# Re-timed software pipeline of a cross-attention kernel: value evacuation one trip later, softmax steps and denominator sums moved, next batch's work spread over the result loop

A Trainium2 kernel in Tile, reviewed for correctness before it was run.

## The reference

~~~python
import numpy as np
import jax
import jax.numpy as jnp
def _softmax(x, axis=-1):
    return jax.nn.softmax(x, axis=axis)
def _gelu(x):
    return jax.nn.gelu(x, approximate=True)
def _silu(x):
    return jax.nn.silu(x)
def _sigmoid(x):
    return jax.nn.sigmoid(x)
def _layernorm(x, axis=-1, eps=1e-05):
    m = jnp.mean(x, axis=axis, keepdims=True)
    v = jnp.var(x, axis=axis, keepdims=True)
    return (x - m) / jnp.sqrt(v + eps)
def _scatter_add(tgt, idx, src, axis=0):
    return tgt.at[idx].add(src)
def _segment_sum(src, seg, n):
    return jax.ops.segment_sum(src, seg, n)
kernel_name = 'mk_xattn_seq_d1_seqx_r2_d3dc25'
def setup_inputs(seed: int=0):
    np.random.seed(seed)
    _w = jnp.asarray
    def _rec_inputs():
        import jax
        import jax.numpy as jnp
        _rk = jax.random.key(seed)
        x = -0.0003929 + 0.9999 * jax.random.normal(jax.random.fold_in(_rk, 1), (8, 512, 1024), jnp.float32)
        _lenS = 512 - jax.random.randint(jax.random.fold_in(_rk, 7), (8,), 0, max(1, 512 // 4) + 1, jnp.int32)
        _lenS2 = 512 - jax.random.randint(jax.random.fold_in(_rk, 8), (8,), 0, max(1, 512 // 4) + 1, jnp.int32)
        _ctx_2048P = jax.random.normal(jax.random.fold_in(_rk, 11), (8, 16, 1024), jnp.float32)
        _ctx_2048c = jax.random.dirichlet(jax.random.fold_in(_rk, 511), 0.3 * jnp.ones((16,), jnp.float32), (8, 512))
        _ctx_2048t = jnp.einsum('bsk,bkd->bsd', _ctx_2048c, _ctx_2048P)
        _ctx_2048t = _ctx_2048t * jax.lax.rsqrt(jnp.mean(jnp.square(_ctx_2048t)) + 1e-12) * 0.953939
        ctx_2048 = 2.81802e-05 + 1.00001 * (_ctx_2048t + 0.3 * jax.random.normal(jax.random.fold_in(_rk, 611), (8, 512, 1024), jnp.float32))
        return (x, ctx_2048)
    x, ctx_2048 = _rec_inputs()
    def _L0_xattn_setup():
        import jax, jax.numpy as jnp
        import numpy as np
        B, C1, C2, N = (8, 512, 512, 1024)
        D = C2 // 8
        key = jax.random.key(seed)
        ks = jax.random.split(key, 8)
        s1 = 1.0 / np.sqrt(C1)
        s2 = 1.0 / np.sqrt(C2)
        return {'x1': jax.random.normal(ks[0], (B, C1, N), jnp.float32), 'x2': jax.random.normal(ks[1], (B, C2, N), jnp.float32), 'Wq': jax.random.uniform(ks[2], (D, C1), jnp.float32, -s1, s1), 'bq': jax.random.uniform(ks[3], (D,), jnp.float32, -s1, s1), 'Wk': jax.random.uniform(ks[4], (D, C2), jnp.float32, -s2, s2), 'bk': jax.random.uniform(ks[5], (D,), jnp.float32, -s2, s2), 'Wv': jax.random.uniform(ks[6], (C1, C2), jnp.float32, -s2, s2), 'bv': jax.random.uniform(ks[7], (C1,), jnp.float32, -s2, s2)}
    _L0_xattn_all = _L0_xattn_setup()
    _L0_xattn_in = {k: v for k, v in _L0_xattn_all.items() if k in ('Wq', 'bq', 'Wk', 'bk', 'Wv', 'bv')}
    del _L0_xattn_all
    return {'x': x, 'ctx_2048': ctx_2048, 'L0_xattn_Wq': _L0_xattn_in['Wq'], 'L0_xattn_bq': _L0_xattn_in['bq'], 'L0_xattn_Wk': _L0_xattn_in['Wk'], 'L0_xattn_bk': _L0_xattn_in['bk'], 'L0_xattn_Wv': _L0_xattn_in['Wv'], 'L0_xattn_bv': _L0_xattn_in['bv']}
def reference(x, ctx_2048, L0_xattn_Wq, L0_xattn_bq, L0_xattn_Wk, L0_xattn_bk, L0_xattn_Wv, L0_xattn_bv):
    import jax
    import jax.numpy as jnp
    def _L0_xattn_ref(x1, x2, Wq, bq, Wk, bk, Wv, bv):
        import jax, jax.numpy as jnp
        import numpy as np
        B, C1, C2, N = (8, 512, 512, 1024)
        D = C2 // 8
        q = jnp.einsum('bcn,dc->bnd', x1, Wq) + bq
        k = jnp.einsum('bcn,dc->bdn', x2, Wk) + bk[:, None]
        v = jnp.einsum('bcn,dc->bdn', x2, Wv) + bv[:, None]
        attn = jax.nn.softmax(jnp.einsum('bnd,bdm->bnm', q, k), axis=2)
        attn_out = jnp.einsum('bcm,bnm->bcn', v, attn)
        return attn_out + x1
    x = _L0_xattn_ref(x, ctx_2048, L0_xattn_Wq, L0_xattn_bq, L0_xattn_Wk, L0_xattn_bk, L0_xattn_Wv, L0_xattn_bv)
    return x
_drawn_inputs = setup_inputs
def setup_inputs(seed=0):
    import zlib
    import numpy as np
    out = dict(_drawn_inputs(seed))
    spreads = {}
    factors = {'L0_xattn_bq': 2.746, 'L0_xattn_bk': 8.0}
    for name, (base, spread) in spreads.items():
        noise = np.random.default_rng([zlib.crc32(name.encode()), seed]).standard_normal(out[name].shape)
        drawn = base * np.exp(spread * noise) if base else spread * noise
        out[name] = jnp.asarray(drawn.astype(out[name].dtype))
    for name, factor in factors.items():
        out[name] = (out[name] * factor).astype(out[name].dtype)
    return out
~~~

## The kernel before

This version passed the check below.

~~~python
from contextlib import ExitStack
import concourse.bass as bass
import concourse.tile as tile
from concourse import mybir
from concourse.bass import ts
from concourse.bass_isa import ReduceOp
from concourse._compat import with_exitstack
F32 = mybir.dt.float32
FR = mybir.dt.float32r
AF = mybir.ActivationFunctionType
ALU = mybir.AluOpType
AX = mybir.AxisListType
T = 4096.0
SPLIT = 1.0 - 2.0**-13
@with_exitstack
def kernel_body(
    ctx: ExitStack,
    tc: tile.TileContext,
    x1: bass.AP,
    x1T: bass.AP,
    x2: bass.AP,
    wqk: bass.AP,
    bqk: bass.AP,
    wvT: bass.AP,
    bv: bass.AP,
    outT: bass.AP,
):
    nc = tc.nc
    P = 128
    B, C, N = x1.shape
    D = wqk.shape[3]
    CT = C // P
    MT = N // P
    H = 512
    QN = 256
    lo, hi = slice(0, D), slice(D, 2 * D)
    const = ctx.enter_context(tc.tile_pool(name="const", bufs=1))
    sb = ctx.enter_context(tc.tile_pool(name="sb", bufs=1))
    dram = ctx.enter_context(tc.tile_pool(name="dram", bufs=2, space=bass.MemoryType.DRAM))
    ps_a = ctx.enter_context(tc.tile_pool(name="ps_a", bufs=3, space=bass.MemoryType.PSUM))
    ps_s = ctx.enter_context(tc.tile_pool(name="ps_s", bufs=1, space=bass.MemoryType.PSUM))
    wqk_sb = const.tile([P, 2, CT, D], F32, name="wqk_sb")
    bqk_sb = const.tile([P, 2], F32, name="bqk_sb")
    seed = const.tile([P, C], F32, name="bv_seed")
    w = {k: const.tile([P, CT, C], FR, name=f"w{k}") for k in "hld"}
    class Batch:
        def __init__(self, b):
            self.b = b
            self.x, self.c, self.v, self.raw, self.top = {}, {}, {}, {}, {}
            self.e, self.es, self.den, self.r, self.mx = {}, {}, {}, {}, {}
            self.X, self.Y, self.y, self.v4 = {}, {}, {}, {}
            self.xq = lambda h, c: self.x[h][:, c, :]
    def f32(t):
        return t.bitcast(F32)
    def load_x(s, x, *halves):
        for h in halves:
            s.x[h] = sb.tile([P, CT, H], F32, tag="x", name=f"x{s.b}_{x.tensor.name}_{h}", bufs=2)
            nc.sync.dma_start(s.x[h], x[s.b].rearrange("(t p) n -> p t n", p=P)[:, :, ts(h, H)])
    def project(s, which, x):
        ps = ps_s.tile([P, 2, H], F32, tag="sc", name=f"ps_{'qk'[which]}_{s.b}")[:, 0, :]
        for c in range(CT):
            for h, r in ((0, lo), (1, hi)):
                nc.tensor.matmul(
                    ps[r, :], wqk_sb[:, which, c, :], x(h, c), start=(c == 0), stop=(c == CT - 1)
                )
        return ps
    def queries(s):
        ps = project(s, 0, s.xq)
        s.q = sb.tile([P, N], F32, tag="q", name=f"q_{s.b}")
        for h, r in ((0, lo), (1, hi)):
            nc.scalar.activation(s.q[r, ts(h, H)], ps[r, :], AF.Identity, bias=bqk_sb[r, 0:1])
        for h, r, o in ((0, lo, hi), (1, hi, lo)):
            nc.sync.dma_start(s.q[o, ts(h, H)], s.q[r, ts(h, H)])
    def keys(s):
        ps = project(s, 1, lambda h, c: s.x[h][:, c, :])
        s.k = sb.tile([P, H], F32, tag="k", name=f"k_{s.b}")
        nc.scalar.activation(s.k, ps, AF.Identity, bias=bqk_sb[:, 1:2])
    def scores(s, Q, part):
        if part == 0:
            s.raw[Q] = sb.tile([P, MT, QN], F32, tag="raw", name=f"e_{s.b}_{Q}", bufs=3)
        ps = ps_s.tile([P, 2, H], F32, tag="sc", name=f"ps_s_{s.b}_{Q}_{part}")
        for z in range(2):
            i = 2 * part + z
            for g, r in ((0, lo), (1, hi)):
                nc.tensor.matmul(
                    ps[:, g, ts(z, QN)], s.k[r, ts(i, P)], s.q[r, ts(Q, QN)], start=True, stop=True,
                    skip_group_check=True,
                )
        to = s.raw[Q].rearrange("p (g i) n -> p g i n", g=2)[:, :, 2 * part : 2 * part + 2, :]
        nc.scalar.copy(to, ps.rearrange("p g (i n) -> p g i n", i=2))
    def highest(s, Q):
        r = s.raw[Q]
        f = sb.tile([P, 4, QN], F32, tag="fold", name=f"max_{s.b}_{Q}")
        nc.vector.tensor_tensor(f, r[:, 0:4, :], r[:, 4:8, :], ALU.max)
        nc.vector.tensor_tensor(f[:, 0:2, :], f[:, 0:2, :], f[:, 2:4, :], ALU.max)
        nc.vector.tensor_tensor(f[:, 0, :], f[:, 0, :], f[:, 1, :], ALU.max)
        s.top[Q] = sb.tile([P, QN], F32, tag="top", name=f"top_{s.b}_{Q}", bufs=2)
        nc.gpsimd.partition_all_reduce(s.top[Q], f[:, 0, :], P, ReduceOp.max)
    def unit(s, u):
        return s.raw[u // 2][:, :, ts(u % 2, P)]
    def lower(s, u):
        e = unit(s, u)
        top = s.top[u // 2][:, ts(u % 2, P)].unsqueeze(1).to_broadcast([P, MT, P])
        nc.vector.tensor_tensor(e, e, top, ALU.subtract)
    def exponential(s, u):
        e = unit(s, u)
        nc.scalar.activation(e, e, AF.Exp)
    def half_of(k, shape, name):
        return sb.tile(shape, FR, tag=f"k{k}", name=f"k{k}_{name}", bufs=5)
    def high(s, u):
        e = unit(s, u)
        s.e[u] = {"h": half_of("h", [P, MT, P], f"e{s.b}_{u}")}
        nc.scalar.activation(s.e[u]["h"], e, AF.Copy, scale=SPLIT)
    def rests(s, u):
        e, k = unit(s, u), s.e[u]
        k["l"] = half_of("l", [P, MT, P], f"e{s.b}_{u}")
        k["d"] = half_of("d", [P, MT, P], f"e{s.b}_{u}")
        nc.vector.tensor_tensor(k["l"], e, f32(k["h"]), ALU.subtract)
        nc.vector.scalar_tensor_tensor(k["d"], f32(k["l"]), -T, f32(k["h"]), ALU.mult, ALU.add)
    def begin_sum(s, Q):
        s.es[Q] = sb.tile([P, 4, QN], F32, tag="es", name=f"es_{s.b}_{Q}")
        nc.scalar.copy(s.es[Q], s.raw[Q][:, 0:4, :])
        nc.gpsimd.dma_start(s.es[Q], s.raw[Q][:, 4:8, :], accum_op=ALU.add)
    def total(s, Q):
        den = sb.tile([P, 4 * QN], F32, tag="den", name=f"den_{s.b}_{Q}")
        nc.gpsimd.partition_all_reduce(den, s.es[Q].rearrange("p g n -> p (g n)"), P, ReduceOp.add)
        row = dram.tile([1, 4 * QN], F32, tag="row", name=f"row_{s.b}_{Q}")
        nc.gpsimd.dma_start(row, den[0:1, :])
        few = sb.tile([P, 2, 4], F32, tag="few", name=f"few_{s.b}_{Q}", bufs=2)
        with nc.allow_non_contiguous_dma(reason="one row to a column"):
            for t in range(2):
                nc.gpsimd.dma_start(few[:, t, :], row.rearrange("o (g t p) -> t p (o g)", g=4, t=2)[t])
        s.den[Q] = few
    def shares(s, Q):
        r = sb.tile([P, 3, 2], F32, tag="r", name=f"r_{s.b}_{Q}", bufs=2)
        nc.vector.tensor_reduce(r[:, 0, :], s.den[Q], axis=AX.X, op=ALU.add)
        nc.vector.reciprocal(r[:, 0, :], r[:, 0, :])
        nc.vector.tensor_scalar_mul(r[:, 1, :], r[:, 0, :], 1.0 + 1.0 / T)
        nc.vector.tensor_scalar_mul(r[:, 2, :], r[:, 0, :], 1.0 / T)
        s.r[Q] = r
    def chunk(s, k):
        src = s.x[k // 2][:, :, ts(k % 2, QN)]
        p = {z: half_of(z, [P, CT, QN], f"x{s.b}_{k}") for z in "hld"}
        nc.scalar.activation(p["h"], src, AF.Copy, scale=SPLIT)
        s.c[k] = p
        def rest():
            nc.vector.tensor_tensor(p["l"], src, f32(p["h"]), ALU.subtract)
            nc.vector.scalar_tensor_tensor(p["d"], f32(p["l"]), -T, f32(p["h"]), ALU.mult, ALU.add)
        return rest
    def seed_x(s, j):
        s.X[j] = ps_a.tile([P, C], F32, tag="X", name=f"ps_vX_{s.b}_{j}")
        nc.scalar.copy(s.X[j], seed)
    def values(s, j):
        k, cols = s.c[j // 2], ts(j % 2, P)
        s.Y[j] = ps_a.tile([P, C], F32, tag="Y", name=f"ps_vY_{s.b}_{j}")
        for z, ps in (("d", s.Y[j]), ("h", s.X[j]), ("l", s.X[j])):
            for c in range(CT):
                nc.tensor.matmul(
                    ps, k[z][:, c, cols], w[z][:, c, :], start=(z == "d" and c == 0),
                    stop=(z != "h" and c == CT - 1), skip_group_check=True,
                )
        s.y[j] = sb.tile([P, C], F32, tag="y", name=f"vy_{s.b}_{j}", bufs=2)
        nc.scalar.copy(s.y[j], s.Y[j])
    def take_values(s, j):
        if j % 2 == 0:
            s.v4[j // 2] = sb.tile([P, 2, C], F32, tag="v4", name=f"v4_{s.b}_{j // 2}")
        nc.vector.scalar_tensor_tensor(s.v4[j // 2][:, j % 2, :], s.X[j], T + 1.0, s.y[j], ALU.mult, ALU.subtract)
    def high_values(s, p):
        s.v[p] = {z: sb.tile([P, 2, C], FR, tag=f"v{z}{p}", name=f"v{z}_{s.b}_{p}") for z in "hld"}
        nc.scalar.activation(s.v[p]["h"], s.v4[p], AF.Copy, scale=SPLIT / T)
    def rest_values(s, p):
        v = s.v[p]
        nc.vector.scalar_tensor_tensor(v["l"], f32(v["h"]), -T, s.v4[p], ALU.mult, ALU.add)
        nc.vector.tensor_tensor(v["d"], f32(v["h"]), f32(v["l"]), ALU.subtract)
    def results(s, u, hook=None):
        e = s.e[u]
        X = ps_a.tile([P, C], F32, tag="X", name=f"ps_oX_{s.b}_{u}")
        Y = ps_a.tile([P, C], F32, tag="Y", name=f"ps_oY_{s.b}_{u}")
        for m in range(MT):
            v = s.v[m // 2]
            for z, ps in (("d", Y), ("h", X), ("l", X)):
                nc.tensor.matmul(
                    ps, e[z][:, m, :], v[z][:, m % 2, :], start=(m == 0 and z != "l"),
                    stop=(m == MT - 1 and z != "h"), skip_group_check=True,
                )
            if m == MT // 2 - 1 and hook:
                hook()
        s.X[u], s.Y[u] = X, Y
    def take_results(s, u):
        r = s.r[u // 2]
        y = sb.tile([P, C], F32, tag="y", name=f"oy_{s.b}_{u}", bufs=2)
        nc.scalar.activation(y, s.Y[u], AF.Identity, scale=r[:, 2, u % 2 : u % 2 + 1])
        o = sb.tile([P, C], F32, tag="o", name=f"o_{s.b}_{u}", bufs=4)
        nc.vector.scalar_tensor_tensor(o, s.X[u], r[:, 1, u % 2 : u % 2 + 1], y, ALU.mult, ALU.subtract)
        nc.gpsimd.dma_start(o, x1T[s.b, ts(u, P), :], accum_op=ALU.add)
        nc.sync.dma_start(outT[s.b, ts(u, P), :], o)
    def split_weights():
        raw = sb.tile([P, CT, C], F32, tag="raw", name="w_raw", bufs=3)
        big = sb.tile([P, CT, C], F32, tag="raw", name="w_big", bufs=3)
        nc.sync.dma_start(raw, wvT)
        yield
        for z in (slice(0, 2), slice(2, 4)):
            nc.scalar.activation(w["h"][:, z], raw[:, z], AF.Copy, scale=SPLIT)
            nc.scalar.mul(big[:, z], raw[:, z], T)
            nc.vector.scalar_tensor_tensor(w["l"][:, z], f32(w["h"][:, z]), -T, big[:, z], ALU.mult, ALU.add)
            nc.vector.tensor_tensor(w["d"][:, z], f32(w["h"][:, z]), f32(w["l"][:, z]), ALU.subtract)
    def head(s):
        nc.scalar.dma_start(wqk_sb, wqk)
        nc.gpsimd.dma_start(bqk_sb, bqk)
        nc.gpsimd.dma_start(seed, bv.broadcast_to([P, C]))
        load_x(s, x2, 0, 1)
        weights = split_weights()
        next(weights)
        x1_sb = {}
        for h in range(2):
            for z in range(2):
                x1_sb[h, z] = t = sb.tile([P, 2, H], F32, tag=f"v{'hl'[z]}{2 + h}", name=f"x1_head_{h}{z}")
                nc.sync.dma_start(
                    t, x1[s.b, 2 * z * P : 2 * (z + 1) * P, ts(h, H)].rearrange("(t p) n -> p t n", p=P)
                )
        warm = const.tile([P, C], F32, name="warm")
        nc.vector.memset(warm, 0.0)
        for i in range(3):
            ps = ps_a.tile([P, C], F32, tag="X", name=f"ps_warm{i}")
            nc.tensor.matmul(ps, warm[:, 0:P], warm, start=True, stop=True)
        nc.scalar.activation(warm[:, 0:1], warm[:, 0:1], AF.Exp)
        rest = chunk(s, 0)
        rest()
        keys(s)
        for _ in weights:
            pass
        nc.scalar.mul(seed, seed, T / (T + 1.0))
        seed_x(s, 0)
        seed_x(s, 1)
        for k in (1, 2, 3):
            chunk(s, k)()
        s.xq = lambda h, c: x1_sb[h, c // 2][:, c % 2, :]
    def first_values(s, n):
        for j in range(MT):
            values(s, j)
            if j + 2 < MT:
                seed_x(s, j + 2)
            take_values(s, j)
            if j % 2:
                high_values(s, j // 2)
            if j == 2:
                queries(s)
            if j == 3:
                scores(s, 0, 0)
                scores(s, 0, 1)
                highest(s, 0)
            if j == 4:
                lower(s, 0)
                exponential(s, 0)
                high(s, 0)
                scores(s, 1, 0)
            if j == 5:
                lower(s, 1)
                exponential(s, 1)
                high(s, 1)
                rests(s, 0)
                scores(s, 1, 1)
                begin_sum(s, 0)
                load_x(n, x1, 0, 1)
            if j == 6:
                scores(s, 2, 0)
                highest(s, 1)
                rests(s, 1)
                total(s, 0)
            if j % 2:
                rest_values(s, j // 2)
        lower(s, 2)
        exponential(s, 2)
        high(s, 2)
    def later_values(s, n):
        rests(s, 0)
        for j in range(MT):
            values(s, j)
            if j in (2, 4):
                scores(s, 1, j // 2 - 1)
            if j == 6:
                scores(s, 2, 0)
            if j + 2 < MT:
                seed_x(s, j + 2)
            if j == 0:
                rest = chunk(s, 2)
            if j == 1:
                lower(s, 1)
                exponential(s, 1)
                high(s, 1)
            take_values(s, j)
            if j % 2:
                high_values(s, j // 2)
            if j == 0:
                rest()
            if j == 2:
                rest = chunk(s, 3)
                rest()
                begin_sum(s, 0)
            if j == 3:
                rests(s, 1)
            if j == 4:
                highest(s, 1)
                if n:
                    load_x(n, x1, 0, 1)
            if j == 5:
                lower(s, 2)
                exponential(s, 2)
                high(s, 2)
                total(s, 0)
            if j % 2:
                rest_values(s, j // 2)
    def all_results(s, n):
        for u in range(MT):
            hook = {0: lambda: scores(s, 2, 1), 1: lambda: scores(s, 3, 0), 2: lambda: scores(s, 3, 1)}
            if n:
                hook |= {3: lambda: queries(n), 5: lambda: keys(n), 6: lambda: scores(n, 0, 0), 7: lambda: scores(n, 0, 1)}
            results(s, u, hook.get(u))
            if u % 2 == 1 and u < 7:
                total(s, u // 2 + 1)
            if n and u == 3:
                load_x(n, x2, 0, 1)
            if u:
                take_results(s, u - 1)
            if n and u == 7:
                seed_x(n, 0)
                seed_x(n, 1)
            if n and u in (5, 6):
                rest = chunk(n, u - 5)
            if u + 2 < MT:
                rests(s, u + 2)
            if u in (0, 2):
                highest(s, u // 2 + 2)
            if u + 3 < MT:
                lower(s, u + 3)
                exponential(s, u + 3)
                high(s, u + 3)
                if u % 2 == 0:
                    begin_sum(s, u // 2 + 1)
            if n and u in (5, 6):
                rest()
            if u % 2 == 0:
                shares(s, u // 2)
        if n:
            highest(n, 0)
            lower(n, 0)
            exponential(n, 0)
            high(n, 0)
        take_results(s, MT - 1)
    states = [Batch(b) for b in range(B)] + [None]
    with tc.manual_schedule():
        head(states[0])
        for b in range(B):
            s, n = states[b : b + 2]
            (later_values if b else first_values)(s, n)
            all_results(s, n)
_OUT = (8, 1024, 512)
def kernel(x, ctx_2048, L0_xattn_Wq, L0_xattn_bq, L0_xattn_Wk, L0_xattn_bk, L0_xattn_Wv, L0_xattn_bv):
    import numpy as _np
    import concourse.bacc as _bacc
    import concourse.tile as _tile
    from concourse.bass_utils import run_bass_kernel_spmd as _run
    laid = {
        "x1": _np.asarray(x),
        "x1T": _np.asarray(x).transpose(0, 2, 1),
        "x2": _np.asarray(ctx_2048),
        "wqk": _np.stack([_np.asarray(L0_xattn_Wq), _np.asarray(L0_xattn_Wk)]).reshape(2, 64, 4, 128).transpose(3, 0, 2, 1),
        "bqk": _np.stack([_np.asarray(L0_xattn_bq), _np.asarray(L0_xattn_bk)] * 2).reshape(2, 2, 64).transpose(0, 2, 1).reshape(128, 2),
        "wvT": _np.asarray(L0_xattn_Wv).reshape(512, 4, 128).transpose(2, 1, 0),
        "bv": _np.asarray(L0_xattn_bv).reshape(1, 512),
    }
    nc = _bacc.Bacc("TRN2", target_bir_lowering=False, num_devices=1, dynamic_dma_scratch_size=8192)
    arrays, args = {}, []
    for name, a in laid.items():
        a = _np.ascontiguousarray(a)
        arrays[f"in_{name}_dram"] = a
        args.append(nc.dram_tensor(f"in_{name}_dram", a.shape, mybir.dt.from_np(a.dtype), kind="ExternalInput").ap())
    args.append(nc.dram_tensor("out_0_dram", _OUT, F32, kind="ExternalOutput").ap())
    with _tile.TileContext(nc) as tc:
        kernel_body(tc, *args)
    r = _run(nc, [arrays], core_ids=[0])
    return r.results[0]["out_0_dram"].transpose(0, 2, 1)
~~~

## The change

The change aims to keep TensorE fed by moving evacuations and softmax work away from the points where matmuls wait for them. In later batches each value tile is evacuated one trip after its matmuls, and the last result of the previous batch is taken during the next batch's first trip. The next batch's queries, keys and first two score blocks are spread over the result loop through per-`m` hooks, and its four chunks are issued in the loop body, at u=4 to u=7. The small denominator transfers move from the GpSimd queue to the sync queue.

~~~diff
--- before.py
+++ after.py
@@ -124,13 +124,13 @@
     def total(s, Q):
         den = sb.tile([P, 4 * QN], F32, tag="den", name=f"den_{s.b}_{Q}")
         nc.gpsimd.partition_all_reduce(den, s.es[Q].rearrange("p g n -> p (g n)"), P, ReduceOp.add)
         row = dram.tile([1, 4 * QN], F32, tag="row", name=f"row_{s.b}_{Q}")
-        nc.gpsimd.dma_start(row, den[0:1, :])
+        nc.sync.dma_start(row, den[0:1, :])
         few = sb.tile([P, 2, 4], F32, tag="few", name=f"few_{s.b}_{Q}", bufs=2)
         with nc.allow_non_contiguous_dma(reason="one row to a column"):
             for t in range(2):
-                nc.gpsimd.dma_start(few[:, t, :], row.rearrange("o (g t p) -> t p (o g)", g=4, t=2)[t])
+                nc.sync.dma_start(few[:, t, :], row.rearrange("o (g t p) -> t p (o g)", g=4, t=2)[t])
         s.den[Q] = few
     def shares(s, Q):
         r = sb.tile([P, 3, 2], F32, tag="r", name=f"r_{s.b}_{Q}", bufs=2)
         nc.vector.tensor_reduce(r[:, 0, :], s.den[Q], axis=AX.X, op=ALU.add)
@@ -158,11 +158,11 @@
                 nc.tensor.matmul(
                     ps, k[z][:, c, cols], w[z][:, c, :], start=(z == "d" and c == 0),
                     stop=(z != "h" and c == CT - 1), skip_group_check=True,
                 )
+    def take_values(s, j):
         s.y[j] = sb.tile([P, C], F32, tag="y", name=f"vy_{s.b}_{j}", bufs=2)
         nc.scalar.copy(s.y[j], s.Y[j])
-    def take_values(s, j):
         if j % 2 == 0:
             s.v4[j // 2] = sb.tile([P, 2, C], F32, tag="v4", name=f"v4_{s.b}_{j // 2}")
         nc.vector.scalar_tensor_tensor(s.v4[j // 2][:, j % 2, :], s.X[j], T + 1.0, s.y[j], ALU.mult, ALU.subtract)
     def high_values(s, p):
@@ -171,9 +171,9 @@
     def rest_values(s, p):
         v = s.v[p]
         nc.vector.scalar_tensor_tensor(v["l"], f32(v["h"]), -T, s.v4[p], ALU.mult, ALU.add)
         nc.vector.tensor_tensor(v["d"], f32(v["h"]), f32(v["l"]), ALU.subtract)
-    def results(s, u, hook=None):
+    def results(s, u, hooks=None):
         e = s.e[u]
         X = ps_a.tile([P, C], F32, tag="X", name=f"ps_oX_{s.b}_{u}")
         Y = ps_a.tile([P, C], F32, tag="Y", name=f"ps_oY_{s.b}_{u}")
         for m in range(MT):
@@ -182,10 +182,10 @@
                 nc.tensor.matmul(
                     ps, e[z][:, m, :], v[z][:, m % 2, :], start=(m == 0 and z != "l"),
                     stop=(m == MT - 1 and z != "h"), skip_group_check=True,
                 )
-            if m == MT // 2 - 1 and hook:
-                hook()
+            if hooks and m in hooks:
+                hooks[m]()
         s.X[u], s.Y[u] = X, Y
     def take_results(s, u):
         r = s.r[u // 2]
         y = sb.tile([P, C], F32, tag="y", name=f"oy_{s.b}_{u}", bufs=2)
@@ -234,8 +234,11 @@
         seed_x(s, 1)
         for k in (1, 2, 3):
             chunk(s, k)()
         s.xq = lambda h, c: x1_sb[h, c // 2][:, c % 2, :]
+    def soften(s, u):
+        lower(s, u)
+        exponential(s, u)
     def first_values(s, n):
         for j in range(MT):
             values(s, j)
             if j + 2 < MT:
@@ -249,15 +252,13 @@
                 scores(s, 0, 0)
                 scores(s, 0, 1)
                 highest(s, 0)
             if j == 4:
-                lower(s, 0)
-                exponential(s, 0)
+                soften(s, 0)
                 high(s, 0)
                 scores(s, 1, 0)
             if j == 5:
-                lower(s, 1)
-                exponential(s, 1)
+                soften(s, 1)
                 high(s, 1)
                 rests(s, 0)
                 scores(s, 1, 1)
                 begin_sum(s, 0)
@@ -265,95 +266,109 @@
             if j == 6:
                 scores(s, 2, 0)
                 highest(s, 1)
                 rests(s, 1)
-                total(s, 0)
+            if j == 7:
+                soften(s, 2)
+                high(s, 2)
+                soften(s, 3)
+                begin_sum(s, 1)
+                scores(s, 2, 1)
+                highest(s, 2)
             if j % 2:
                 rest_values(s, j // 2)
-        lower(s, 2)
-        exponential(s, 2)
-        high(s, 2)
-    def later_values(s, n):
-        rests(s, 0)
+        total(s, 0)
+    def later_values(s, n, p):
         for j in range(MT):
             values(s, j)
-            if j in (2, 4):
-                scores(s, 1, j // 2 - 1)
-            if j == 6:
-                scores(s, 2, 0)
+            if j in (3, 5):
+                scores(s, 2, j // 2 - 1)
+            if j == 0:
+                take_results(p, MT - 1)
+                if n:
+                    load_x(n, x1, 0, 1)
+                soften(s, 1)
+                highest(s, 1)
+            else:
+                take_values(s, j - 1)
             if j + 2 < MT:
                 seed_x(s, j + 2)
-            if j == 0:
-                rest = chunk(s, 2)
+            if j in (3, 5, 7):
+                high_values(s, j // 2 - 1)
             if j == 1:
-                lower(s, 1)
-                exponential(s, 1)
+                high(s, 0)
+                begin_sum(s, 0)
+            if j == 2:
+                rests(s, 0)
                 high(s, 1)
-            take_values(s, j)
-            if j % 2:
-                high_values(s, j // 2)
-            if j == 0:
-                rest()
-            if j == 2:
-                rest = chunk(s, 3)
-                rest()
-                begin_sum(s, 0)
-            if j == 3:
+                soften(s, 2)
+            if j in (3, 5, 7):
+                rest_values(s, j // 2 - 1)
+            if j == 4:
                 rests(s, 1)
-            if j == 4:
-                highest(s, 1)
-                if n:
-                    load_x(n, x1, 0, 1)
-            if j == 5:
-                lower(s, 2)
-                exponential(s, 2)
+                soften(s, 3)
                 high(s, 2)
                 total(s, 0)
-            if j % 2:
-                rest_values(s, j // 2)
+            if j == 5:
+                begin_sum(s, 1)
+            if j == 6:
+                highest(s, 2)
+        take_values(s, MT - 1)
+        high_values(s, 3)
+        rest_values(s, 3)
     def all_results(s, n):
         for u in range(MT):
-            hook = {0: lambda: scores(s, 2, 1), 1: lambda: scores(s, 3, 0), 2: lambda: scores(s, 3, 1)}
+            hooks = {0: {1: lambda: scores(s, 3, 0)}, 1: {3: lambda: scores(s, 3, 1)}}.get(u, {})
             if n:
-                hook |= {3: lambda: queries(n), 5: lambda: keys(n), 6: lambda: scores(n, 0, 0), 7: lambda: scores(n, 0, 1)}
-            results(s, u, hook.get(u))
+                hooks |= {
+                    0: {5: lambda: queries(n)},
+                    4: {3: lambda: keys(n)},
+                    5: {1: lambda: scores(n, 0, 0), 5: lambda: scores(n, 0, 1)},
+                    6: {3: lambda: scores(n, 1, 0)},
+                    7: {1: lambda: scores(n, 1, 1)},
+                }.get(u, {})
+            if u + 4 < MT:
+                lower(s, u + 4)
+            results(s, u, hooks)
+            if n and u == 0:
+                load_x(n, x2, 0, 1)
             if u % 2 == 1 and u < 7:
                 total(s, u // 2 + 1)
-            if n and u == 3:
-                load_x(n, x2, 0, 1)
             if u:
                 take_results(s, u - 1)
+            if 0 < u + 3 < MT:
+                high(s, u + 3)
+            if u + 4 < MT:
+                exponential(s, u + 4)
+            if n and u >= 4:
+                rest = chunk(n, u - 4)
+            if u + 2 < MT:
+                rests(s, u + 2)
+            if n and u >= 4:
+                rest()
+            if u == 1:
+                highest(s, 3)
+            if n and u == 6:
+                highest(n, 0)
             if n and u == 7:
                 seed_x(n, 0)
                 seed_x(n, 1)
-            if n and u in (5, 6):
-                rest = chunk(n, u - 5)
-            if u + 2 < MT:
-                rests(s, u + 2)
-            if u in (0, 2):
-                highest(s, u // 2 + 2)
-            if u + 3 < MT:
-                lower(s, u + 3)
-                exponential(s, u + 3)
-                high(s, u + 3)
-                if u % 2 == 0:
-                    begin_sum(s, u // 2 + 1)
-            if n and u in (5, 6):
-                rest()
+                soften(n, 0)
+            if u in (1, 3):
+                begin_sum(s, u // 2 + 2)
             if u % 2 == 0:
                 shares(s, u // 2)
-        if n:
-            highest(n, 0)
-            lower(n, 0)
-            exponential(n, 0)
-            high(n, 0)
-        take_results(s, MT - 1)
+        if not n:
+            take_results(s, MT - 1)
     states = [Batch(b) for b in range(B)] + [None]
     with tc.manual_schedule():
         head(states[0])
         for b in range(B):
             s, n = states[b : b + 2]
-            (later_values if b else first_values)(s, n)
+            if b:
+                later_values(s, n, states[b - 1])
+            else:
+                first_values(s, n)
             all_results(s, n)
 _OUT = (8, 1024, 512)
 def kernel(x, ctx_2048, L0_xattn_Wq, L0_xattn_bq, L0_xattn_Wk, L0_xattn_bk, L0_xattn_Wv, L0_xattn_bv):
     import numpy as _np
~~~

## The check

The check is the build for the chip, then a run in the instruction-level simulator with its race detector on. The run must end, and the outputs must be finite and agree with the reference within bounds. The ways it can end:

A. it passes
B. a data race: two accesses to the same memory (SBUF, PSUM or DRAM) that nothing orders, a PSUM bank conflict among them
C. a semaphore race: a wait that different increments can meet, or an increment or clear that is not ordered with a wait and can change what the wait sees
D. deadlock or hang: instructions wait on each other for ever, whether the build finds the cycle, the simulator stops, or the run times out
E. NaN or inf turns up in an output or on the way
F. wrong values: finite, but they differ from the reference by more than the check allows
G. a read of memory that was never written or still holds another tile's data, or an access out of bounds
H. the build refuses the kernel: no space, an operand or instruction that the hardware rules do not allow, or a check of the builder such as low-precision accumulation
I. the chip stops the program with an error

## The review, before the run

The whole body runs under `with tc.manual_schedule():`, so each engine is taken to execute in code order. A tile gets its slot at its first write, once every accessor of the slot's previous tile is done. The main risk is therefore a first write placed ahead of the old tile's last read. No tile shape or `bufs` value changed.

**Tags that hold up**
- `kh`/`kl`/`kd` (5 slots): the result loop peaks at four live, e5, e6, e7 and c0 at u=4. In `later_values`, `high(s, 0)` makes five. `high(s, 1)` at j=2 takes c0's slot after `values(1)`, and `high(s, 2)` at j=4 takes c1's after `values(3)`.
- `raw` (3): `scores(s, 3, 0)` at u=0 needs raw 0, whose last reader `rests(s, 1)` ran at j=6 or j=4. The next batch's blocks at u=5, u=6 and j=3 also find their slots drained.
- `top` (2): `highest(s, 2)` follows `soften(s, 1)`, and `highest(s, 3)` follows `soften(s, 3)`.
- `x` (2): `queries(n)` at u=0 precedes `load_x(n, x2, 0, 1)`. All four chunks finish by u=7, before the next x1 load.
- PSUM: 3 X + 3 Y + 2 `sc` = 8 banks. `take_results(p, MT - 1)` precedes `seed_x(s, 2)`, so X never needs a fourth bank.
- `row` to `few`: both are now sync DMAs. The Trainium skill's DMA page says one queue does not order a write and a later read. The DRAM tile's tracked dependency supplies the wait.
- Numerics: expressions and accumulation flags are unchanged. Each `begin_sum` follows both exponentials of its block.

**`es`, one slot, first batch**
- `begin_sum(s, 0)` runs at j=5 and `begin_sum(s, 1)` at j=7. `total(s, 0)` now stands after the loop; previously it was at j=6.
- `nc.scalar.copy(s.es[Q], ...)` for Q=1 needs the slot of es 0. That slot is released only after the `partition_all_reduce` in `total(s, 0)`.
- On GpSimd, the accumulating DMA of `begin_sum(s, 1)` stands ahead of that reduction and needs the blocked copy.
- A second chain closes even if DMA issue is ordered separately. The ScalarE copy in `scores(s, 2, 1)` sits behind the blocked copy. `highest(s, 2)` needs that copy, and its GpSimd reduction precedes the one in `total(s, 0)`.
- Later batches alternate correctly: sum 0 at j=1, total 0 at j=4, sum 1 at j=5, total 1 at u=1.

**`v4`, one slot, every later batch**
- `take_values(s, j - 1)` at j=1 and j=2 fills v4 pair 0. At j=3 it runs for index 2 and makes the first write to pair 1.
- Only afterwards in j=3 come `high_values(s, j // 2 - 1)` and `rest_values(s, j // 2 - 1)` for pair 0, which read the old tile.
- VectorE's `scalar_tensor_tensor` into pair 1 waits for the release of pair 0. That release needs VectorE's `rest_values(s, 0)`, which is queued behind it. The cycle lies within one engine.
- The same inversion recurs at j=5 and j=7. In `first_values` the order is sound, because `rest_values` at odd j precedes the next even `take_values`.

There is little room to add a slot: the tags total about 214 KiB of 216 KiB after the 8 KiB DMA scratch.

The order of `es` and `v4` deserves the least trust. If the scheduler were free to pull ready work forward, both inversions would dissolve and the kernel would probably pass. The name of the mode and the hand-placed hooks speak against that freedom. If a slot were instead handed over early, the late reads would hit another tile's bytes.

A 13%, B 2%, C 1%, D 75%, E 1%, F 2%, G 4%, H 2%, I 0%.

Forecast: D

## The result

The version deadlocked.

~~~text
DeadlockException: Deadlock detected!
Tile ps_s_0_3_0_440 (needed by I-441, InstMatmult from kernel.py::85) is waiting for a slot of tag 'sc' of pool 'ps_s' (bufs=1); all of that tag's slots are held by ps_s_0_2_1_409.
Tile es_0_1_406 (needed by I-407, InstTensorCopy from kernel.py::122) is waiting for a slot of tag 'es' of pool 'sb' (bufs=1); all of that tag's slots are held by es_0_0_337.
If the tiles on a line above must be live at the same time, raise bufs= for their tag or give some of them another tag.
  line 394, in kernel: with _tile.TileContext(nc) as tc:
~~~

## The repair

A later version passed the same check. Against the failing version:

~~~diff
--- before.py
+++ after.py
@@ -271,12 +271,12 @@
                 soften(s, 2)
                 high(s, 2)
                 soften(s, 3)
+                total(s, 0)
                 begin_sum(s, 1)
                 scores(s, 2, 1)
                 highest(s, 2)
             if j % 2:
                 rest_values(s, j // 2)
-        total(s, 0)
     def later_values(s, n, p):
         for j in range(MT):
             values(s, j)
@@ -292,7 +292,7 @@
                 take_values(s, j - 1)
             if j + 2 < MT:
                 seed_x(s, j + 2)
-            if j in (3, 5, 7):
+            if j in (2, 4, 6):
                 high_values(s, j // 2 - 1)
             if j == 1:
                 high(s, 0)
@@ -301,7 +301,7 @@
                 rests(s, 0)
                 high(s, 1)
                 soften(s, 2)
-            if j in (3, 5, 7):
+            if j in (2, 4, 6):
                 rest_values(s, j // 2 - 1)
             if j == 4:
                 rests(s, 1)
@@ -317,10 +317,10 @@
         rest_values(s, 3)
     def all_results(s, n):
         for u in range(MT):
-            hooks = {0: {1: lambda: scores(s, 3, 0)}, 1: {3: lambda: scores(s, 3, 1)}}.get(u, {})
+            hooks = {0: {0: lambda: scores(s, 3, 0), 5: lambda: scores(s, 3, 1)}}.get(u, {})
             if n:
                 hooks |= {
-                    0: {5: lambda: queries(n)},
+                    1: {1: lambda: queries(n)},
                     4: {3: lambda: keys(n)},
                     5: {1: lambda: scores(n, 0, 0), 5: lambda: scores(n, 0, 1)},
                     6: {3: lambda: scores(n, 1, 0)},
@@ -329,7 +329,7 @@
             if u + 4 < MT:
                 lower(s, u + 4)
             results(s, u, hooks)
-            if n and u == 0:
+            if n and u == 1:
                 load_x(n, x2, 0, 1)
             if u % 2 == 1 and u < 7:
                 total(s, u // 2 + 1)
@@ -339,13 +339,11 @@
                 high(s, u + 3)
             if u + 4 < MT:
                 exponential(s, u + 4)
-            if n and u >= 4:
-                rest = chunk(n, u - 4)
             if u + 2 < MT:
                 rests(s, u + 2)
             if n and u >= 4:
-                rest()
-            if u == 1:
+                chunk(n, u - 4)()
+            if u == 0:
                 highest(s, 3)
             if n and u == 6:
                 highest(n, 0)
~~~

## Which parts matter

Each of these was run through the same check:

- the repair without its part at lines 342 to 348 (from `if n and u >= 4:`) of the failing version: passed the check
- the repair without its part at lines 295 to 304 (from `if j in (3, 5, 7):`) of the failing version: deadlocked ("DeadlockException: Deadlock detected! / Tile ps_vX_1_5_986 (needed by I-987, InstTensorCopy from kernel.py::152) is waiting for a slot of tag 'X' of pool 'ps_a' (bufs=3); all of that tag's slots are held by ps_vX_1_2_910, ps_vX_1_3_929, ps_vX_1_4_952. / Tile v4_1_1_984 (needed by I-985, InstTensorScalarPtr from kernel.py::167) is waiting for a slot of tag 'v4' of pool 'sb' (bufs=1); all of that tag's slots are held by v4_1_0_927.")
- the repair without its part at lines 320 to 323 (from `hooks = {0: {1: lambda: scores(s, 3, 0)}, 1: {3: lambda: scores(s, 3, `) of the failing version: deadlocked ("DeadlockException: Deadlock detected! / Tile q_1_467 (needed by I-468, InstActivation from kernel.py::71) is waiting for a slot of tag 'q' of pool 'sb' (bufs=1); all of that tag's slots are held by q_0_223. / Tile ps_s_0_3_1_511 (needed by I-512, InstMatmult from kernel.py::85) is waiting for a slot of tag 'sc' of pool 'ps_s' (bufs=1); all of that tag's slots are held by ps_q_1_458.")
- the repair without its part at lines 332 to 332 (from `if n and u == 0:`) of the failing version: gave wrong values ("output 0 (8, 512, 1024): relative error 5.062e-01 (under 2e-2 is asked for); farthest at (4, 13, 829): -2.928737163543701 for 2.48051118850708")
- only the part of the repair at lines 274 to 274 (from `begin_sum(s, 1)`) of the failing version: deadlocked, as before
- only the part of the repair at lines 295 to 304 (from `if j in (3, 5, 7):`) of the failing version: deadlocked, as before

## Why

The fault is the order of statements around single-slot tags. A new tile's first write stands ahead of the old tile's last read, on queues that `tc.manual_schedule()` keeps in code order.

**The printed deadlock (`es`, bufs=1, batch 0).**
1. In `first_values`, `begin_sum(s, 0)` at j=5 writes es 0. The last access to es 0 is the `partition_all_reduce` in `total(s, 0)`. The change moved that call from j=6 to after the loop.
2. At j=7 `begin_sum(s, 1)`, which the change moved there from u=0 of the result loop, issues `nc.scalar.copy(s.es[Q], ...)` for es 1. This is I-407. It waits for es 0's slot.
3. Behind it in code order come the GpSimd accumulating DMA of the same `begin_sum`, then `scores(s, 2, 1)`, then `highest(s, 2)`. The DMA needs the blocked copy.
4. `scores(s, 2, 1)` ends in a ScalarE copy queued behind I-407. `highest(s, 2)` reads what that copy writes, and its GpSimd reduction stands ahead of the one in `total(s, 0)`.
5. So the reduction that would free es 0 waits, through GpSimd and ScalarE, on I-407.

The `sc` line is a consequence. `scores(s, 3, 0)`, at u=0 and m=1, needs the slot of `ps_s_0_2_1_409`, whose draining copy is the one stuck behind I-407. The tool prints the waiters and holders. The GpSimd leg is read from the code.

**Two more inversions lie behind it in code order.**
- `v4` (bufs=1), every later batch. `take_values(s, 2)` at j=3 first-writes pair 1 before `high_values` and `rest_values` of pair 0 in the same trip. Without the part at lines 295 to 304 the build stops at `v4_1_1_984` against `v4_1_0_927`. The X line there follows from it: `seed_x(s, 5)` needs the slot of X 2, which the blocked `take_values(s, 2)` reads.
- `q` and `sc` (bufs=1). `queries(n)` at u=0, m=5 first-writes the new q, while `scores(s, 3, 1)` at u=1, m=3 still reads the old one. That later matmul needs the `sc` slot held by the queries' PSUM tile, which the blocked activation and the second one queued behind it drain. Without the part at lines 320 to 323 the build stops on exactly this pair.

**What the repair does.** Each move puts the last reader ahead of the next first write, so these are cures.
- `total(s, 0)` now precedes `begin_sum(s, 1)`.
- `high_values` and `rest_values` run at j=2, 4, 6, right after the pair's second half is taken.
- Both halves of `scores(s, 3, ...)` run at u=0, and `queries(n)` at u=1.

The move of `load_x(n, x2, 0, 1)` to u=1 cures no deadlock. It accompanies the move of `queries(n)`: `load_x` rebinds `s.x`, so queries issued after it project x2. Leaving it out gave wrong values. In the failing version `queries(n)` still came first.

The part at lines 342 to 348, covering the chunk order and `highest(s, 3)`, is not needed. The repair passed without it. The transfers moved to `nc.sync` and `soften` stand unchanged in the passing version, so they are not the cause.

**Not settled.** No run leaves out only the move of `total(s, 0)`. The run with only line 274 "deadlocked, as before", without its text. It does not show whether the old call after the loop was deleted in that run, nor which cycle stopped it. The run with only lines 295 to 304 deadlocked too, which fits the untouched `es` order. Moving `total(s, 0)` alone, with its old call deleted, should still stop at `q` (not run).

## On a chip

Nothing reaches the chip, because the build raises `DeadlockException` on leaving the TileContext. If the same instruction orders and waits were issued on a chip they should hang, since the Trainium skill's page on debugging hangs names an unsatisfiable set of semaphore waits as a cause. No chip run is shown.

## The review in hindsight

The review was right, and its `es` section decided it. It placed `total(s, 0)` after the loop, behind `begin_sum(s, 1)` and `highest(s, 2)`, and followed the wait through ScalarE and GpSimd back to the blocked copy. The message names the same pair, es 1 waiting on es 0. Its `v4` inversion was confirmed by the run that left out lines 295 to 304.

There is a real gap: the `q` tag is never examined. The line "`queries(n)` at u=0 precedes `load_x(n, x2, 0, 1)`" checks only the `x` buffer. The PSUM line adds up banks and does not ask who drains the single `sc` slot. `s.q = sb.tile([P, N], F32, tag="q", ...)` has one slot by the pool's default. The hooks put `queries(n)` at u=0, m=5 and `scores(s, 3, 1)`, which reads the old q, at u=1, m=3. Comparing those two places would have shown the third cycle.

The remark that both inversions "would dissolve" under a freer scheduler is therefore incomplete, as it counts two where the code holds three.

## What to carry to other kernels

When a software pipeline is re-timed under a fixed schedule, list every tag with one slot and check that the old tile's last reader stands before the new tile's first write in code order. Look for readers as well as writers: here `queries(n)` writes the new `q` while `scores(s, 3, 1)`, later in code order, still reads the old one. One deadlock message can hide others later in the code: the two further cycles here are named in the messages of runs that had the rest of the repair in place, not in the first message. When a consumer is moved later, move the load that replaces its input too, or the build may pass and the values be wrong.
